# Layer norm feeding top-2 expert MLPs and a selective state-space scan

A Trainium2 kernel in raw Bass, and a series of changes to it. Each change is traced through the code, then its result is given.

Over eight batches of 512 tokens the vector engine normalises `x_sb` into `xn_st`, the tensor engine's `turn` transposes it through `bank[0]` and ScalarE's rescaled copy `xh_st` through `bank[1]`, and router logits collect in `bank[2]`. The `experts` loops then run gate, up and down matmuls for every expert and add the gated results into `acc`, which is `x_sb` itself. The scan phase loops over 16 states per batch: ScalarE forms `da`, Pool forms `dbuT`, the tensor engine transposes, and the vector engine scans and sums. While one batch is scanned, `front` prepares the next one in the banks `FB`, including a softplus split between ScalarE and Pool. Ordering between engines is by named semaphores, most of whose thresholds are computed from loop indices such as batch and state.

## The inputs

The reference program's inputs, by name, type and shape:

~~~text
L0_attn_x: float32 [8, 512, 128]
L0_attn_norm_w: float32 [128]
L0_attn_in_proj_w: float32 [512, 128]
L0_attn_conv_w: float32 [256, 1, 4]
L0_attn_conv_b: float32 [256]
L0_attn_x_proj_w: float32 [40, 256]
L0_attn_dt_proj_w: float32 [256, 8]
L0_attn_dt_proj_b: float32 [256]
L0_attn_A_log: float32 [256, 16]
L0_attn_D_param: float32 [256]
L0_attn_out_proj_w: float32 [128, 256]
L0_ffn_w_router: float32 [8, 128]
L0_ffn_w_gate: float32 [8, 128, 352]
L0_ffn_w_up: float32 [8, 128, 352]
L0_ffn_w_down: float32 [8, 352, 128]
~~~

## The kernel

This version passes the check below.

~~~python
import numpy as np
import concourse.bass as bass
from concourse import mybir
from contextlib import ExitStack
FP32 = mybir.dt.float32
ALU = mybir.AluOpType
ACT = mybir.ActivationFunctionType
AX = mybir.AxisListType
def build(nc, x, norm_w, w_in, conv_w, conv_b, x_proj, dt_proj, dt_b, a_log, d_par, w_out,
          w_router, w_gate, w_up, w_down, ident, rank8, out):
    P = 128
    NB, T, H = 8, 512, 128
    TT = T // P
    NT = NB * TT
    NH = 2
    C = NH * P
    S = 16
    K = conv_w.shape[0]
    R = dt_proj.shape[0]
    E, F = w_gate.shape[0], w_gate.shape[2]
    FC = [(0, 128), (128, 128), (256, F - 256)]
    LN_EPS = 1e-5
    RMS_EPS = float(np.finfo(np.float32).eps)
    ST_LN, ST_RMS, ST_NORM, ST_TOP = 7, 15, 20, 33
    ctx = ExitStack()
    with ctx:
        def sb(name, shape, dt=FP32):
            return ctx.enter_context(nc.sbuf_tensor(name, shape, dt))
        def sem(name):
            return ctx.enter_context(nc.semaphore(name))
        id_sb = sb("id_sb", [P, P])
        rank_sb = sb("rank_sb", [P, E])
        nw_sb = sb("nw_sb", [P, 1])
        win_sb = sb("win_sb", [P, NH * C])
        cw_sb = sb("cw_sb", [P, K, C])
        wk_sb = sb("wk_sb", [P, K, C])
        wz_sb = sb("wz_sb", [P, C])
        cb_sb = sb("cb_sb", [P, NH])
        xp_sb = sb("xp_sb", [P, NH, R + 2 * S])
        dtw_sb = sb("dtw_sb", [R, C])
        dtb_sb = sb("dtb_sb", [P, NH])
        a_sb = sb("a_sb", [P, NH, S])
        d_sb = sb("d_sb", [P, NH])
        wo_sb = sb("wo_sb", [P, NH, H])
        wr_sb = sb("wr_sb", [P, E])
        wg_sb = sb("wg_sb", [P, E, F])
        wu_sb = sb("wu_sb", [P, E, F])
        wd_sb = sb("wd_sb", [P, E, 3, H])
        x_sb = sb("x_sb", [P, NT, H])
        stat = sb("stat", [P, NT, 6])
        tmp = [sb(f"tmp{i}", [P, NT]) for i in range(4)]
        mean = sb("mean", [P, NT])
        rstd = sb("rstd", [P, NT])
        rms = sb("rms", [P, NT])
        xn_st = sb("xn_st", [P, TT, H])
        xh_st = sb("xh_st", [P, TT, H])
        xnT = sb("xnT", [P, NB * T])
        xhT = sb("xhT", [P, NB, T + K - 1])
        xnT_st = sb("xnT_st", [P, T])
        lg = sb("lg", [P, NT, E])
        oh1 = sb("oh1", [P, NT, E])
        oh2 = sb("oh2", [P, NT, E])
        key = sb("key", [P, NT, E])
        m1 = sb("m1", [P, NT])
        m2 = sb("m2", [P, NT])
        kk = sb("kk", [P, NT])
        p1 = sb("p1", [P, NT])
        p2 = sb("p2", [P, NT])
        gates = sb("gates", [P, NT, E])
        acc = x_sb
        sg = sb("sg", [P, 3, T])
        hT = sb("hT", [P, 3, T])
        u_sb = [sb(f"u_sb{i}", [P, NH, T]) for i in range(2)]
        zs_sb = [sb(f"zs_sb{i}", [P, NH, T]) for i in range(2)]
        delta = [sb(f"delta{i}", [P, NH, T]) for i in range(2)]
        duT = [sb(f"duT{i}", [P, TT, C]) for i in range(2)]
        bc_sb = [sb(f"bc_sb{i}", [P, TT, 2 * S]) for i in range(2)]
        dtr_sb = sb("dtr_sb", [R, T])
        sp_m = sb("sp_m", [P, NH, T])
        sp_a = sb("sp_a", [P, NH, T])
        sp_y = sb("sp_y", [P, NH, T])
        sp_l = sb("sp_l", [P, NH, T])
        sp_d = sb("sp_d", [P, NH, T])
        du = sb("du", [P, NH, T])
        dbuT = [sb(f"dbuT{i}", [P, TT, C]) for i in range(2)]
        parts = [xnT[:, i * NH * T:(i + 1) * NH * T].rearrange("p (a c) -> p a c", a=NH) for i in range(4)]
        da, h_sb = parts[0:2], parts[2:4]
        y_sb = sb("y_sb", [P, TT, C])
        g_sb = sb("g_sb", [P, NH, T])
        bank = [ctx.enter_context(nc.psum_tensor(f"bank{i}", [P, 512], FP32)) for i in range(8)]
        DBU = bank[0:2]
        HT = [bank[2 + q][:, :].rearrange("p (a c) -> p a c", a=2) for q in range(2)]
        FB = bank[4:6]
        names = """in_small in_taps in_x in_moe w_scaled a_ready stats_bn st rms_rt xn_w xh_w xn_pe xnT_a xnT_c xh_pe xhT_c
                   lgmm lg_c rt exp_rt rt_p x_pad acc_w g_mm u_mm sg_rdy ht_w y_mm ep_acc gates_rdy
                   dbuT_rdy dbu_rdy da_rdy h_rdy ht_rdy y_acc
                   xc_mm u_rdy dtr_mm dtr_rdy v_mm v_out bc_mm bc_rdy z_mm z_rdy sp_exp sp_ln
                   sp_pool delta_rdy du_rdy dut_mm dut_rdy yb_mm g_sum g_rdy o_mm o_rdy o_out pool_go""".split()
        s = {k: sem(k) for k in names}
        def wait(eng, name, val):
            if isinstance(val, int) and val <= 0:
                return
            eng.wait_ge(s[name], val)
        block = ctx.enter_context(nc.Block())
        x_v = x.rearrange("(n p) h -> p n h", p=P)
        out_v = out.rearrange("(n p) h -> p n h", p=P)
        SMALL = 16 * 12
        @block.sync
        def _(sp):
            for b in range(NB):
                sp.dma_start(x_sb[:, b * TT:(b + 1) * TT, :], x_v[:, b * TT:(b + 1) * TT, :]).then_inc(s["in_x"], 16)
            sp.dma_start(wg_sb[:, :, :], w_gate.rearrange("e h f -> h e f")).then_inc(s["in_moe"], 16)
            sp.dma_start(wu_sb[:, :, :], w_up.rearrange("e h f -> h e f")).then_inc(s["in_moe"], 16)
            for c, (f0, fn) in enumerate(FC):
                sp.dma_start(wd_sb[0:fn, :, c, :], w_down[:, f0:f0 + fn, :].rearrange("e f h -> f e h")).then_inc(s["in_moe"], 16)
            for b in range(NB):
                sp.wait_ge(s["o_rdy"], b + 1)
                sp.dma_start(out_v[:, b * TT:(b + 1) * TT, :], acc[:, b * TT:(b + 1) * TT, :]).then_inc(s["o_out"], 16)
            sp.wait_ge(s["o_out"], 16 * NB)
        @block.scalar
        def _(act):
            for dst, src in ((id_sb[:, :], ident), (rank_sb[:, :], rank8), (nw_sb[:, :], norm_w), (win_sb[:, :], w_in),
                             (cb_sb[:, :], conv_b), (dtb_sb[:, :], dt_b), (d_sb[:, :], d_par), (dtw_sb[:, :], dt_proj),
                             (wr_sb[:, :], w_router), (xp_sb[:, :, :], x_proj), (wo_sb[:, :, :], w_out),
                             (a_sb[:, :, :], a_log)):
                act.dma_start(dst, src).then_inc(s["in_small"], 16)
            act.wait_ge(s["in_small"], SMALL)
            nc.scalar.activation(a_sb[:, :, :], a_sb[:, :, :], ACT.Exp).then_inc(s["a_ready"], 1)
            act.wait_ge(s["st"], ST_LN)
            nc.scalar.activation(tmp[1][:, :], tmp[0][:, :], ACT.Sqrt).then_inc(s["rms_rt"], 1)
            act.wait_ge(s["st"], ST_RMS)
            nc.scalar.activation(tmp[1][:, :], tmp[0][:, :], ACT.Sqrt).then_inc(s["rms_rt"], 1)
            act.wait_ge(s["st"], ST_NORM)
            def rescale(b):
                act.wait_ge(s["xn_w"], b * TT + TT)
                wait(act, "xh_pe", b)
                for t in range(TT):
                    nc.scalar.activation(xh_st[:, t, :], xn_st[:, t, :], ACT.Copy,
                                         scale=rms[:, bass.ds(b * TT + t, 1)]).then_inc(s["xh_w"], 1)
                act.wait_ge(s["xn_pe"], b + 1)
                wait(act, "lgmm", TT * b)
                act.wait_ge(s["xnT_c"], b + 1)
                nc.scalar.activation(xnT_st[:, :], bank[0][:, :], ACT.Copy).then_inc(s["xnT_a"], 1)
                act.wait_ge(s["xh_pe"], b + 1)
                nc.scalar.activation(xhT[:, bass.ds(b, 1), K - 1:], bank[1][:, :], ACT.Copy).then_inc(s["xhT_c"], 1)
            rescale(0)
            with act.Fori(1, NB) as b:
                rescale(b)
            act.wait_ge(s["st"], ST_TOP)
            nc.scalar.activation(p2[:, :], kk[:, :], ACT.Exp).then_inc(s["exp_rt"], 1)
            def gate_silu(b):
                for e in range(E):
                    for c, (f0, fn) in enumerate(FC):
                        m = b * E + e
                        act.wait_ge(s["g_mm"], m * 3 + c + 1)
                        wait(act, "ht_w", 3 * (m - 1) + c + 1)
                        nc.scalar.activation(sg[0:fn, c, :], bank[c][0:fn, :], ACT.Silu).then_inc(s["sg_rdy"], 1)
            gate_silu(0)
            with act.Fori(1, NB) as b:
                gate_silu(b)
            def step(b, q, k, more):
                n = b * S + k
                for hf in range(NH):
                    wait(act, "h_rdy", 2 * (n - 2) + hf + 1)
                    if k == 0 and hf == 0:
                        act.wait_ge(s["delta_rdy"], b + 1)
                    nc.scalar.activation(da[k % 2][:, hf, :], delta[q][:, hf, :], ACT.Exp,
                                         scale=a_sb[:, hf, k:k + 1]).then_inc(s["da_rdy"], 1)
                if more:
                    front(b + 1, 1 - q, k)
            def front(b, q, k):
                if k == 4:
                    wait(act, "g_sum", 2 * (b - 1))
                    wait(act, "du_rdy", b - 1)
                    for hf in range(NH):
                        act.wait_ge(s["xc_mm"], 2 * b + hf + 1)
                        nc.scalar.activation(u_sb[q][:, hf, :], FB[hf][:, :], ACT.Silu,
                                             bias=cb_sb[:, hf:hf + 1]).then_inc(s["u_rdy"], 1)
                    act.wait_ge(s["dtr_mm"], b + 1)
                    nc.scalar.activation(dtr_sb[:, :], FB[0][0:R, :], ACT.Copy).then_inc(s["dtr_rdy"], 1)
                if k == 6:
                    wait(act, "delta_rdy", b)
                    for hf in range(NH):
                        act.wait_ge(s["v_mm"], 2 * b + hf + 1)
                        nc.scalar.activation(sp_m[:, hf, :], FB[1 - hf][:, :], ACT.Relu, bias=dtb_sb[:, hf:hf + 1])
                        nc.scalar.activation(sp_a[:, hf, :], FB[1 - hf][:, :], ACT.Abs,
                                             bias=dtb_sb[:, hf:hf + 1]).then_inc(s["v_out"], 1)
                    act.wait_ge(s["v_out"], 2 * b + 2)
                    nc.scalar.activation(sp_y[:, :, :], sp_a[:, :, :], ACT.Exp, scale=-1.0).then_inc(s["sp_exp"], 1)
                    act.wait_ge(s["sp_pool"], 4 * b + 1)
                    nc.scalar.activation(sp_l[:, :, :], sp_d[:, :, :], ACT.Ln).then_inc(s["sp_ln"], 1)
                if k == 7:
                    act.wait_ge(s["bc_mm"], b + 1)
                    nc.scalar.activation(bc_sb[q][:, :, :], FB[1][:, 0:TT * 2 * S].rearrange("p (t c) -> p t c", t=TT),
                                         ACT.Copy).then_inc(s["bc_rdy"], 1)
                if k == 9:
                    wait(act, "g_rdy", 2 * (b - 1))
                    for hf in range(NH):
                        act.wait_ge(s["z_mm"], 2 * b + hf + 1)
                        nc.scalar.activation(zs_sb[q][:, hf, :], FB[hf][:, :], ACT.Silu).then_inc(s["z_rdy"], 1)
                if k in (13, 14):
                    i = k - 13
                    act.wait_ge(s["dut_mm"], 2 * b + i + 1)
                    nc.scalar.activation(duT[q][:, 2 * i:2 * i + 2, :], FB[1 - i][:, :].rearrange("p (a c) -> p a c", a=2),
                                         ACT.Copy).then_inc(s["dut_rdy"], 1)
            for k in range(S):
                front(0, 0, k)
            act.wait_ge(s["y_mm"], NB * E)
            for k in range(S):
                step(0, 0, k, True)
            with act.Fori(0, (NB - 2) // 2) as j:
                for k in range(S):
                    step(2 * j + 1, 1, k, True)
                for k in range(S):
                    step(2 * j + 2, 0, k, True)
            for k in range(S):
                step(NB - 1, 1, k, False)
        @block.gpsimd
        def _(pool):
            with nc.allow_non_contiguous_dma(reason="taps over all partitions"):
                pool.dma_start(cw_sb[:, :, :].rearrange("p k c -> p (k c)"),
                               conv_w.rearrange("(a k) c -> a (k c)", a=1).to_broadcast([P, K * C])).then_inc(s["in_taps"], 16)
            nc.gpsimd.memset(xhT[:, :, 0:K - 1], 0.0).then_inc(s["x_pad"], 1)
            pool.wait_ge(s["in_small"], SMALL)
            pool.wait_ge(s["in_taps"], 16)
            pool.wait_ge(s["a_ready"], 1)
            nc.gpsimd.tensor_scalar(a_sb[:, :, :], a_sb[:, :, :], -1.0, 1.0, ALU.mult, ALU.mult).then_inc(s["w_scaled"], 1)
            nc.gpsimd.tensor_scalar(wz_sb[:, :], win_sb[:, C:2 * C], nw_sb[:, 0:1], 1.0, ALU.mult, ALU.mult).then_inc(s["w_scaled"], 1)
            nc.gpsimd.tensor_scalar(wk_sb[:, 0, :], win_sb[:, 0:C], nw_sb[:, 0:1], 1.0, ALU.mult, ALU.mult).then_inc(s["w_scaled"], 1)
            pool.wait_ge(s["w_scaled"], 3)
            for k in range(K - 1, -1, -1):
                nc.gpsimd.tensor_tensor(wk_sb[:, k, :], wk_sb[:, 0, :], cw_sb[:, k, :], ALU.mult).then_inc(s["w_scaled"], 1)
            with pool.Fori(0, NB) as b:
                pool.wait_ge(s["xn_w"], b * TT + TT)
                nc.gpsimd.tensor_tensor(acc[:, bass.ds(b * TT, TT), :], x_sb[:, bass.ds(b * TT, TT), :], xn_st[:, :, :],
                                        ALU.add).then_inc(s["acc_w"], 1)
            def step(b, q, k, more, back):
                n = b * S + k
                wait(pool, "dbu_rdy", 2 * (n - 1))
                if k == 0:
                    pool.wait_ge(s["dut_rdy"], 2 * b + 2)
                pool.sem_inc(s["pool_go"], 1)
                for t in range(TT):
                    last = nc.gpsimd.tensor_scalar(dbuT[k % 2][:, t, :], duT[q][:, t, :], bc_sb[q][:, t, k:k + 1], 1.0,
                                                   ALU.mult, ALU.mult)
                last.then_inc(s["dbuT_rdy"], 1)
                if back and k == 3:
                    gate(b - 1, 1 - q)
                if more:
                    front(b + 1, 1 - q, k)
            def gate(b, q):
                for hf in range(NH):
                    pool.wait_ge(s["g_sum"], 2 * b + hf + 1)
                    if hf == 0:
                        pool.wait_ge(s["z_rdy"], 2 * b + 2)
                    nc.gpsimd.tensor_tensor(g_sb[:, hf, :], g_sb[:, hf, :], zs_sb[q][:, hf, :], ALU.mult).then_inc(s["g_rdy"], 1)
            def front(b, q, k):
                if k == 6:
                    pool.wait_ge(s["sp_exp"], b + 1)
                    pool.sem_inc(s["pool_go"], 1)
                    nc.gpsimd.tensor_scalar(sp_d[:, :, :], sp_y[:, :, :], 1.0, 1.0, ALU.add, ALU.mult).then_inc(s["sp_pool"], 1)
                    pool.wait_ge(s["sp_pool"], 4 * b + 1)
                    pool.wait_ge(s["sp_ln"], b + 1)
                    pool.sem_inc(s["pool_go"], 1)
                    nc.gpsimd.tensor_scalar(sp_d[:, :, :], sp_d[:, :, :], -1.0, 1.0, ALU.add, ALU.mult).then_inc(s["sp_pool"], 1)
                    pool.wait_ge(s["sp_pool"], 4 * b + 2)
                    nc.gpsimd.tensor_tensor(sp_y[:, :, :], sp_y[:, :, :], sp_d[:, :, :], ALU.subtract).then_inc(s["sp_pool"], 1)
                if k == 7:
                    pool.wait_ge(s["sp_pool"], 4 * b + 3)
                    nc.gpsimd.tensor_tensor(sp_l[:, :, :], sp_l[:, :, :], sp_y[:, :, :], ALU.add).then_inc(s["sp_pool"], 1)
                if k == 8:
                    pool.wait_ge(s["sp_pool"], 4 * b + 4)
                    wait(pool, "da_rdy", 2 * S * (b - 1))
                    nc.gpsimd.tensor_tensor(delta[q][:, :, :], sp_l[:, :, :], sp_m[:, :, :], ALU.add).then_inc(s["delta_rdy"], 1)
                if k == 9:
                    pool.wait_ge(s["delta_rdy"], b + 1)
                    wait(pool, "dut_mm", 2 * b)
                    nc.gpsimd.tensor_tensor(du[:, :, :], delta[q][:, :, :], u_sb[q][:, :, :], ALU.mult).then_inc(s["du_rdy"], 1)
            for k in range(S):
                front(0, 0, k)
            for k in range(S):
                step(0, 0, k, True, False)
            with pool.Fori(0, (NB - 2) // 2) as j:
                for k in range(S):
                    step(2 * j + 1, 1, k, True, True)
                for k in range(S):
                    step(2 * j + 2, 0, k, True, True)
            for k in range(S):
                step(NB - 1, 1, k, False, True)
            gate(NB - 1, 1)
        @block.vector
        def _(dve):
            cnt = [0]
            def st(ins):
                cnt[0] += 1
                ins.then_inc(s["st"], 1)
                dve.wait_ge(s["st"], cnt[0])
            dve.wait_ge(s["in_x"], NB * 16)
            with dve.Fori(0, NB) as b:
                for t in range(TT):
                    nc.vector.bn_stats(stat[:, b * TT + t, :], x_sb[:, b * TT + t, :]).then_inc(s["stats_bn"], 1)
            dve.wait_ge(s["stats_bn"], NT)
            me, mo = stat[:, :, 1], stat[:, :, 4]
            var, v1, a, root = tmp[2], tmp[0], tmp[3], tmp[1]
            def inverse_root(dst, roots):
                dve.wait_ge(s["rms_rt"], roots)
                st(nc.vector.reciprocal(dst[:, :], root[:, :]))
                st(nc.vector.tensor_tensor(a[:, :], dst[:, :], dst[:, :], ALU.mult))
                st(nc.vector.tensor_tensor(a[:, :], a[:, :], v1[:, :], ALU.mult))
                st(nc.vector.tensor_scalar(a[:, :], a[:, :], -0.5, 1.5, ALU.mult, ALU.add))
                st(nc.vector.tensor_tensor(dst[:, :], dst[:, :], a[:, :], ALU.mult))
            st(nc.vector.tensor_tensor(mean[:, :], me, mo, ALU.add))
            st(nc.vector.tensor_tensor(a[:, :], me, mo, ALU.subtract))
            st(nc.vector.tensor_tensor(v1[:, :], stat[:, :, 2], stat[:, :, 5], ALU.add))
            st(nc.vector.tensor_scalar(mean[:, :], mean[:, :], 0.5, None, ALU.mult))
            st(nc.vector.scalar_tensor_tensor(a[:, :], a[:, :], 0.25, a[:, :], ALU.mult, ALU.mult))
            st(nc.vector.scalar_tensor_tensor(var[:, :], v1[:, :], 1.0 / H, a[:, :], ALU.mult, ALU.add))
            st(nc.vector.tensor_scalar(v1[:, :], var[:, :], LN_EPS, None, ALU.add))
            assert cnt[0] == ST_LN
            inverse_root(rstd, 1)
            st(nc.vector.tensor_tensor(a[:, :], rstd[:, :], rstd[:, :], ALU.mult))
            st(nc.vector.tensor_tensor(a[:, :], a[:, :], var[:, :], ALU.mult))
            st(nc.vector.tensor_scalar(v1[:, :], a[:, :], RMS_EPS, None, ALU.add))
            assert cnt[0] == ST_RMS
            inverse_root(rms, 2)
            def norm(b):
                wait(dve, "xh_w", TT * b)
                wait(dve, "acc_w", b)
                wait(dve, "xn_pe", b)
                for t in range(TT):
                    i = b * TT + t
                    nc.vector.tensor_scalar(xn_st[:, t, :], x_sb[:, bass.ds(i, 1), :], mean[:, bass.ds(i, 1)],
                                            rstd[:, bass.ds(i, 1)], ALU.subtract, ALU.mult).then_inc(s["xn_w"], 1)
                dve.wait_ge(s["xn_pe"], b + 1)
                nc.vector.tensor_copy(xnT[:, bass.ds(b * T, T)], bank[0][:, :]).then_inc(s["xnT_c"], 1)
            norm(0)
            with dve.Fori(1, NB) as b:
                norm(b)
            dve.wait_ge(s["lgmm"], NT)
            bcast = lambda v: v[:, :].unsqueeze(2).to_broadcast([P, NT, E])
            ranks = rank_sb[:, :].unsqueeze(1).to_broadcast([P, NT, E])
            dve.wait_ge(s["in_small"], SMALL)
            st(nc.vector.tensor_copy(lg[:, :, :].rearrange("p n e -> p (n e)"), bank[2][:, 0:NT * E]))
            for m, oh in ((m1, oh1), (m2, oh2)):
                st(nc.vector.tensor_reduce(m[:, :], lg[:, :, :], AX.X, ALU.max))
                st(nc.vector.tensor_tensor(key[:, :, :], lg[:, :, :], bcast(m), ALU.is_equal))
                st(nc.vector.tensor_tensor(key[:, :, :], key[:, :, :], ranks, ALU.mult))
                st(nc.vector.tensor_reduce(kk[:, :], key[:, :, :], AX.X, ALU.max))
                st(nc.vector.tensor_tensor(oh[:, :, :], bcast(kk), ranks, ALU.is_equal))
                if m is m1:
                    st(nc.vector.scalar_tensor_tensor(lg[:, :, :], oh[:, :, :], -3.0e38, lg[:, :, :], ALU.mult, ALU.add))
            st(nc.vector.tensor_tensor(kk[:, :], m2[:, :], m1[:, :], ALU.subtract))
            assert cnt[0] == ST_TOP
            dve.wait_ge(s["exp_rt"], 1)
            st(nc.vector.tensor_scalar(p1[:, :], p2[:, :], 1.0, None, ALU.add))
            st(nc.vector.reciprocal(p1[:, :], p1[:, :]))
            st(nc.vector.tensor_tensor(p2[:, :], p2[:, :], p1[:, :], ALU.mult))
            st(nc.vector.tensor_tensor(oh1[:, :, :], oh1[:, :, :], bcast(p1), ALU.mult))
            st(nc.vector.tensor_tensor(oh2[:, :, :], oh2[:, :, :], bcast(p2), ALU.mult))
            st(nc.vector.tensor_tensor(gates[:, :, :], oh1[:, :, :], oh2[:, :, :], ALU.add))
            dve.wait_ge(s["acc_w"], NB)
            def experts(b):
                for e in range(E):
                    m = b * E + e
                    for c, (f0, fn) in enumerate(FC):
                        dve.wait_ge(s["sg_rdy"], 3 * m + c + 1)
                        dve.wait_ge(s["u_mm"], 3 * m + c + 1)
                        if c == 0:
                            wait(dve, "y_mm", m)
                        nc.vector.tensor_tensor(hT[0:fn, c, :], sg[0:fn, c, :], bank[3 + c][0:fn, :],
                                                ALU.mult).then_inc(s["ht_w"], 1)
                    dve.wait_ge(s["y_mm"], m + 1)
                    wait(dve, "ep_acc", m * TT)
                    for t in range(TT):
                        i = b * TT + t
                        nc.vector.scalar_tensor_tensor(acc[:, bass.ds(i, 1), :], bank[6][:, t * H:(t + 1) * H],
                                                       gates[:, bass.ds(i, 1), e], acc[:, bass.ds(i, 1), :],
                                                       ALU.mult, ALU.add).then_inc(s["ep_acc"], 1)
            experts(0)
            with dve.Fori(1, NB) as b:
                experts(b)
            def scans(b, k):
                n = b * S + k
                for hf in range(NH):
                    dve.wait_ge(s["da_rdy"], 2 * n + hf + 1)
                    dve.wait_ge(s["dbu_rdy"], 2 * n + hf + 1)
                    if hf == 0:
                        wait(dve, "ht_rdy", 2 * (n - 1))
                    nc.vector.tensor_tensor_scan(h_sb[k % 2][:, hf, :], da[k % 2][:, hf, :], DBU[hf][:, :], 0.0,
                                                 ALU.mult, ALU.add).then_inc(s["h_rdy"], 1)
            def sums(b, q, k):
                n = b * S + k
                for t in range(TT):
                    if t % 2 == 0:
                        dve.wait_ge(s["ht_rdy"], 2 * n + t // 2 + 1)
                    ct = bc_sb[q][:, t, S + k:S + k + 1]
                    if k == 0:
                        if t == 0:
                            wait(dve, "yb_mm", 2 * b)
                        nc.vector.tensor_scalar(y_sb[:, t, :], HT[t // 2][:, t % 2, :], ct, None,
                                                ALU.mult).then_inc(s["y_acc"], 1)
                    else:
                        dve.wait_ge(s["y_acc"], TT * (n - 1) + t + 1)
                        nc.vector.scalar_tensor_tensor(y_sb[:, t, :], HT[t // 2][:, t % 2, :], ct, y_sb[:, t, :],
                                                       ALU.mult, ALU.add).then_inc(s["y_acc"], 1)
            def skip(b, q):
                wait(dve, "o_mm", b)
                for hf in range(NH):
                    dve.wait_ge(s["yb_mm"], 2 * b + hf + 1)
                    nc.vector.scalar_tensor_tensor(g_sb[:, hf, :], u_sb[q][:, hf, :], d_sb[:, hf:hf + 1], FB[hf][:, :],
                                                   ALU.mult, ALU.add).then_inc(s["g_sum"], 1)
            def store(b):
                dve.wait_ge(s["o_mm"], b + 1)
                a_b = acc[:, bass.ds(b * TT, TT), :]
                nc.vector.tensor_tensor(a_b, FB[0][:, :].rearrange("p (t c) -> p t c", t=TT), a_b,
                                        ALU.add).then_inc(s["o_rdy"], 1)
            def step(b, q, k, back):
                if back and k == 2:
                    skip(b - 1, 1 - q)
                scans(b, k)
                if k > 0:
                    sums(b, q, k - 1)
                elif back:
                    sums(b - 1, 1 - q, S - 1)
                if back and k == 10:
                    store(b - 1)
            dve.wait_ge(s["ep_acc"], NB * E * TT)
            for k in range(S):
                step(0, 0, k, False)
            with dve.Fori(0, (NB - 2) // 2) as j:
                for k in range(S):
                    step(2 * j + 1, 1, k, True)
                for k in range(S):
                    step(2 * j + 2, 0, k, True)
            for k in range(S):
                step(NB - 1, 1, k, True)
            sums(NB - 1, 1, S - 1)
            skip(NB - 1, 1)
            store(NB - 1)
        @block.tensor
        def _(pe):
            MM = nc.tensor.matmul
            pe.wait_ge(s["in_small"], SMALL)
            def turn(b):
                for t in range(TT):
                    pe.wait_ge(s["xn_w"], b * TT + t + 1)
                    if t == 0:
                        wait(pe, "xnT_a", b)
                    last = nc.tensor.transpose(bank[0][:, t * P:(t + 1) * P], xn_st[:, t, :], id_sb[:, :])
                last.then_inc(s["xn_pe"], 1)
                for t in range(TT):
                    pe.wait_ge(s["xh_w"], b * TT + t + 1)
                    if t == 0:
                        wait(pe, "xhT_c", b)
                    last = nc.tensor.transpose(bank[1][:, t * P:(t + 1) * P], xh_st[:, t, :], id_sb[:, :])
                last.then_inc(s["xh_pe"], 1)
                pe.wait_ge(s["xnT_a"], b + 1)
                for t in range(TT):
                    MM(bank[2][:, bass.ds((b * TT + t) * E, E)], xnT_st[:, t * P:(t + 1) * P], wr_sb[:, :],
                       start=True, stop=True).then_inc(s["lgmm"], 1)
            turn(0)
            with pe.Fori(1, NB) as b:
                turn(b)
            pe.wait_ge(s["in_moe"], 16 * 5)
            pe.wait_ge(s["xhT_c"], NB)
            pe.wait_ge(s["st"], ST_TOP)
            def experts(b):
                for e in range(E):
                    m = b * E + e
                    for c, (f0, fn) in enumerate(FC):
                        rhs = xnT[:, bass.ds(b * T, T)]
                        wait(pe, "ht_w", 3 * (m - 1) + c + 1)
                        MM(bank[c][0:fn, :], wg_sb[:, e, f0:f0 + fn], rhs, start=True, stop=True).then_inc(s["g_mm"], 1)
                        MM(bank[3 + c][0:fn, :], wu_sb[:, e, f0:f0 + fn], rhs, start=True, stop=True).then_inc(s["u_mm"], 1)
                    pe.wait_ge(s["ht_w"], 3 * m + 3)
                    wait(pe, "ep_acc", m * TT)
                    for t in range(TT):
                        for c, (f0, fn) in enumerate(FC):
                            last = MM(bank[6][:, t * H:(t + 1) * H], hT[0:fn, c, t * P:(t + 1) * P], wd_sb[0:fn, e, c, :],
                                      start=(c == 0), stop=(c == 2))
                    last.then_inc(s["y_mm"], 1)
            experts(0)
            with pe.Fori(1, NB) as b:
                experts(b)
            def dbu_turn(b, k):
                n = b * S + k
                pe.wait_ge(s["dbuT_rdy"], n + 1)
                for hf in range(NH):
                    wait(pe, "h_rdy", 2 * (n - 1) + hf + 1)
                    for t in range(TT):
                        last = nc.tensor.transpose(DBU[hf][:, t * P:(t + 1) * P], dbuT[k % 2][:, t, hf * P:(hf + 1) * P], id_sb[:, :])
                    last.then_inc(s["dbu_rdy"], 1)
            def h_turn(b, k):
                n = b * S + k
                pe.wait_ge(s["h_rdy"], 2 * n + 2)
                for i in range(2):
                    wait(pe, "y_acc", TT * (n - 1) + 2 * i + 2)
                    for t in (2 * i, 2 * i + 1):
                        for hf in range(NH):
                            last = nc.tensor.transpose(HT[i][:, t % 2, hf * P:(hf + 1) * P], h_sb[k % 2][:, hf, t * P:(t + 1) * P], id_sb[:, :])
                    last.then_inc(s["ht_rdy"], 1)
            def front(b, q, k):
                if k in (2, 3):
                    hf = k - 2
                    if not isinstance(b, int) or b > 1:
                        pe.wait_ge(s["g_sum"], 2 * (b - 2) + hf + 1)
                    for tap in range(K):
                        last = MM(FB[hf][:, :], wk_sb[:, tap, hf * P:(hf + 1) * P], xhT[:, bass.ds(b, 1), tap:tap + T],
                                  start=(tap == 0), stop=(tap == K - 1))
                    last.then_inc(s["xc_mm"], 1)
                if k == 4:
                    pe.wait_ge(s["u_rdy"], 2 * b + 2)
                    for hf in range(NH):
                        last = MM(FB[0][0:R, :], xp_sb[:, hf, 0:R], u_sb[q][:, hf, :], start=(hf == 0), stop=(hf == 1))
                    last.then_inc(s["dtr_mm"], 1)
                if k in (5, 6):
                    hf = k - 5
                    pe.wait_ge(s["dtr_rdy"], b + 1)
                    MM(FB[1 - hf][:, :], dtw_sb[:, hf * P:(hf + 1) * P], dtr_sb[:, :], start=True, stop=True).then_inc(s["v_mm"], 1)
                if k == 6:
                    pe.wait_ge(s["v_out"], 2 * b + 1)
                    for t in range(TT):
                        for hf in range(NH):
                            last = MM(FB[1][:, t * 2 * S:(t + 1) * 2 * S], u_sb[q][:, hf, t * P:(t + 1) * P], xp_sb[:, hf, R:],
                                      start=(hf == 0), stop=(hf == 1))
                    last.then_inc(s["bc_mm"], 1)
                if k in (7, 8):
                    hf = k - 7
                    if hf == 0:
                        pe.wait_ge(s["v_out"], 2 * b + 2)
                    else:
                        pe.wait_ge(s["bc_rdy"], b + 1)
                    MM(FB[hf][:, :], wz_sb[:, hf * P:(hf + 1) * P], xhT[:, bass.ds(b, 1), K - 1:], start=True,
                       stop=True).then_inc(s["z_mm"], 1)
                if k in (13, 14):
                    i = k - 13
                    pe.wait_ge(s["du_rdy"], b + 1)
                    if i == 0:
                        pe.wait_ge(s["z_rdy"], 2 * b + 2)
                    else:
                        wait(pe, "o_rdy", b - 1)
                    for t in (2 * i, 2 * i + 1):
                        for hf in range(NH):
                            last = nc.tensor.transpose(FB[1 - i][:, (t % 2) * C + hf * P:(t % 2) * C + (hf + 1) * P],
                                                       du[:, hf, t * P:(t + 1) * P], id_sb[:, :])
                    last.then_inc(s["dut_mm"], 1)
            def y_turn(b):
                pe.wait_ge(s["y_acc"], TT * S * (b + 1))
                if not isinstance(b, int) or b < NB - 1:
                    pe.wait_ge(s["dut_rdy"], 2 * b + 4)
                for hf in range(NH):
                    for t in range(TT):
                        last = nc.tensor.transpose(FB[hf][:, t * P:(t + 1) * P], y_sb[:, t, hf * P:(hf + 1) * P], id_sb[:, :])
                    last.then_inc(s["yb_mm"], 1)
            def project(b):
                pe.wait_ge(s["g_rdy"], 2 * b + 2)
                if not isinstance(b, int) or b < NB - 1:
                    pe.wait_ge(s["g_sum"], 2 * b + 2)
                for t in range(TT):
                    for hf in range(NH):
                        last = MM(FB[0][:, t * H:(t + 1) * H], g_sb[:, hf, t * P:(t + 1) * P], wo_sb[:, hf, :],
                                  start=(hf == 0), stop=(hf == 1))
                last.then_inc(s["o_mm"], 1)
            def step(b, q, k, more, back):
                dbu_turn(b, k)
                if back and k == 1:
                    y_turn(b - 1)
                if k > 0:
                    h_turn(b, k - 1)
                elif back:
                    h_turn(b - 1, S - 1)
                if more:
                    front(b + 1, 1 - q, k)
                if back and k == 9:
                    if more:
                        pe.wait_ge(s["z_rdy"], 2 * b + 3)
                    project(b - 1)
            pe.wait_ge(s["w_scaled"], 7)
            pe.wait_ge(s["xhT_c"], NB)
            pe.wait_ge(s["x_pad"], 1)
            for k in range(S):
                front(0, 0, k)
            for k in range(S):
                step(0, 0, k, True, False)
            with pe.Fori(0, (NB - 2) // 2) as j:
                for k in range(S):
                    step(2 * j + 1, 1, k, True, True)
                for k in range(S):
                    step(2 * j + 2, 0, k, True, True)
            for k in range(S):
                step(NB - 1, 1, k, False, True)
            h_turn(NB - 1, S - 1)
            y_turn(NB - 1)
            project(NB - 1)
_IN = ["x", "norm_w", "w_in", "conv_w", "conv_b", "x_proj", "dt_proj", "dt_b", "a_log", "d_par", "w_out",
       "w_router", "w_gate", "w_up", "w_down", "ident", "rank8"]
def kernel(L0_attn_x, L0_attn_norm_w, L0_attn_in_proj_w, L0_attn_conv_w, L0_attn_conv_b, L0_attn_x_proj_w,
           L0_attn_dt_proj_w, L0_attn_dt_proj_b, L0_attn_A_log, L0_attn_D_param, L0_attn_out_proj_w,
           L0_ffn_w_router, L0_ffn_w_gate, L0_ffn_w_up, L0_ffn_w_down):
    import concourse.bacc as bacc
    from concourse.bass_utils import run_bass_kernel_spmd
    def halves(a):
        a = np.asarray(a)
        return a.reshape(2, 128, -1).transpose(1, 0, 2)
    arrays = {
        "x": np.asarray(L0_attn_x).reshape(4096, 128),
        "norm_w": np.asarray(L0_attn_norm_w).reshape(128, 1),
        "w_in": np.asarray(L0_attn_in_proj_w).T,
        "conv_w": np.asarray(L0_attn_conv_w)[:, 0, :].T,
        "conv_b": halves(L0_attn_conv_b)[:, :, 0],
        "x_proj": halves(np.asarray(L0_attn_x_proj_w).T),
        "dt_proj": np.asarray(L0_attn_dt_proj_w).T,
        "dt_b": halves(L0_attn_dt_proj_b)[:, :, 0],
        "a_log": halves(L0_attn_A_log),
        "d_par": halves(L0_attn_D_param)[:, :, 0],
        "w_out": halves(np.asarray(L0_attn_out_proj_w).T),
        "w_router": np.asarray(L0_ffn_w_router).T,
        "w_gate": np.asarray(L0_ffn_w_gate),
        "w_up": np.asarray(L0_ffn_w_up),
        "w_down": np.asarray(L0_ffn_w_down),
        "ident": np.eye(128, dtype=np.float32),
        "rank8": np.tile(8.0 - np.arange(8, dtype=np.float32), (128, 1)),
    }
    nc = bacc.Bacc("TRN2", target_bir_lowering=False, num_devices=1)
    sent, args = {}, []
    for name in _IN:
        a = np.ascontiguousarray(arrays[name])
        sent[f"in_{name}"] = a
        args.append(nc.dram_tensor(f"in_{name}", a.shape, mybir.dt.from_np(a.dtype), kind="ExternalInput").ap())
    out = nc.dram_tensor("out", (4096, 128), FP32, kind="ExternalOutput").ap()
    build(nc, *args, out)
    r = run_bass_kernel_spmd(nc, [sent], core_ids=[0])
    return r.results[0]["out"].reshape(8, 512, 128)
~~~

## The check

Each version is built for the chip and then run in the instruction-level simulator with its race detector on. The run must end, and the outputs must be finite and agree with the reference within bounds. A version can fail by a data race (a PSUM bank conflict among them), a semaphore race, a deadlock, NaN or inf, wrong values, a read of memory that it has not written, or a refusal by the build. The simulator fills memory that was never written with NaN and refuses most reads of bytes that still belong to an earlier tile.

## Change 1, to the kernel above

~~~diff
--- before.py
+++ after.py
@@ -187,8 +187,8 @@
                                              bias=dtb_sb[:, hf:hf + 1]).then_inc(s["v_out"], 1)
                     act.wait_ge(s["v_out"], 2 * b + 2)
                     nc.scalar.activation(sp_y[:, :, :], sp_a[:, :, :], ACT.Exp, scale=-1.0).then_inc(s["sp_exp"], 1)
-                    act.wait_ge(s["sp_pool"], 4 * b + 1)
-                    nc.scalar.activation(sp_l[:, :, :], sp_d[:, :, :], ACT.Ln).then_inc(s["sp_ln"], 1)
+                    act.wait_ge(s["sp_exp"], b + 1)
+                    nc.scalar.activation(sp_l[:, :, :], sp_y[:, :, :], ACT.Ln, bias=1.0).then_inc(s["sp_ln"], 1)
                 if k == 7:
                     act.wait_ge(s["bc_mm"], b + 1)
                     nc.scalar.activation(bc_sb[q][:, :, :], FB[1][:, 0:TT * 2 * S].rearrange("p (t c) -> p t c", t=TT),
@@ -258,18 +258,15 @@
                 if k == 6:
                     pool.wait_ge(s["sp_exp"], b + 1)
                     pool.sem_inc(s["pool_go"], 1)
-                    nc.gpsimd.tensor_scalar(sp_d[:, :, :], sp_y[:, :, :], 1.0, 1.0, ALU.add, ALU.mult).then_inc(s["sp_pool"], 1)
-                    pool.wait_ge(s["sp_pool"], 4 * b + 1)
+                    nc.gpsimd.tensor_scalar(sp_d[:, :, :], sp_y[:, :, :], 1.0, -1.0, ALU.add, ALU.add).then_inc(s["sp_pool"], 1)
+                    pool.wait_ge(s["sp_pool"], 3 * b + 1)
                     pool.wait_ge(s["sp_ln"], b + 1)
-                    pool.sem_inc(s["pool_go"], 1)
-                    nc.gpsimd.tensor_scalar(sp_d[:, :, :], sp_d[:, :, :], -1.0, 1.0, ALU.add, ALU.mult).then_inc(s["sp_pool"], 1)
-                    pool.wait_ge(s["sp_pool"], 4 * b + 2)
                     nc.gpsimd.tensor_tensor(sp_y[:, :, :], sp_y[:, :, :], sp_d[:, :, :], ALU.subtract).then_inc(s["sp_pool"], 1)
                 if k == 7:
-                    pool.wait_ge(s["sp_pool"], 4 * b + 3)
+                    pool.wait_ge(s["sp_pool"], 3 * b + 2)
                     nc.gpsimd.tensor_tensor(sp_l[:, :, :], sp_l[:, :, :], sp_y[:, :, :], ALU.add).then_inc(s["sp_pool"], 1)
                 if k == 8:
-                    pool.wait_ge(s["sp_pool"], 4 * b + 4)
+                    pool.wait_ge(s["sp_pool"], 3 * b + 3)
                     wait(pool, "da_rdy", 2 * S * (b - 1))
                     nc.gpsimd.tensor_tensor(delta[q][:, :, :], sp_l[:, :, :], sp_m[:, :, :], ALU.add).then_inc(s["delta_rdy"], 1)
                 if k == 9:
@@ -502,8 +499,7 @@
             def front(b, q, k):
                 if k in (2, 3):
                     hf = k - 2
-                    if not isinstance(b, int) or b > 1:
-                        pe.wait_ge(s["g_sum"], 2 * (b - 2) + hf + 1)
+                    wait(pe, "g_sum", 2 * (b - 1) + hf + 1 if not isinstance(b, int) or b > 1 else 0)
                     for tap in range(K):
                         last = MM(FB[hf][:, :], wk_sb[:, tap, hf * P:(hf + 1) * P], xhT[:, bass.ds(b, 1), tap:tap + T],
                                   start=(tap == 0), stop=(tap == K - 1))
~~~

The change has ScalarE compute `Ln` from `sp_y` with a bias of 1.0, reduces Pool's correction to three `sp_pool` increments per batch, and raises the `g_sum` threshold in the tensor engine's `front`. Two things are to be checked: whether each `sp_pool` threshold matches the increments that precede it, and whether `g_sum` can reach `2 * (b - 1) + hf + 1` without work queued behind that wait.

Per batch Pool's `front` adds to `sp_pool` three times: the merged `tensor_scalar` into `sp_d`, the subtraction into `sp_y`, the addition into `sp_l`. The instructions that follow them wait for `3 * b + 1`, `3 * b + 2` and `3 * b + 3`, so each wait names the increment just before it. Pool's subtraction also waits for `sp_ln`, after `Ln` has read `sp_y`. This place holds.

`g_sum` rises only in the vector engine's `skip`, twice per batch, and batch 0's `skip` runs in batch 1 at `k == 2`. There the tensor engine's `dbu_turn(1, 2)` brings `dbu_rdy` to 2 * 19 = 38, and then `front(2, 0, 2)` asks `g_sum` for 2 * 1 + 0 + 1 = 3.

Batch 0's `skip` supplies 2. The third increment is batch 1's `skip`, in batch 2, behind `scans(1, 3)`. That scan needs `dbu_rdy` at 2 * 19 + 1 = 39, which `dbu_turn(1, 3)` provides, and that call is queued behind the `g_sum` wait. Each engine waits for the other.

Verdict: it deadlocks.

Result: the version deadlocked.

~~~text
DeadlockException: Deadlock detected!
simulate(): machine quiescent with 6 timeline(s) still parked — deadlock:
  Core 0: PE waits for DVE, DVE waits for PE.
  The program has branches, so an instruction said to be still to come may never run.
  Core 0: PE is stuck at I-7321 (FusedRegOps, just before kernel.py:504): g_sum (Sem154) is 2 and must be >= 3. DVE I-2912 (TensorScalarPtr, kernel.py:407) adds 1 on each pass of its loop, and DVE is stuck in that loop at I-2960; 7 more instructions would add to it.
  Core 0: DVE is stuck at I-2960 (EventSemaphore, just before kernel.py:386): dbu_rdy (Sem131) is 38 and must be >= 39. PE I-5300 (Matmult, kernel.py:488) adds 1 on each pass of its loop, and PE is stuck in that loop at I-7321; 95 more instructions would add to it.
[cut]
~~~

## Change 2, to the kernel above

~~~diff
--- before.py
+++ after.py
@@ -187,8 +187,8 @@
                                              bias=dtb_sb[:, hf:hf + 1]).then_inc(s["v_out"], 1)
                     act.wait_ge(s["v_out"], 2 * b + 2)
                     nc.scalar.activation(sp_y[:, :, :], sp_a[:, :, :], ACT.Exp, scale=-1.0).then_inc(s["sp_exp"], 1)
-                    act.wait_ge(s["sp_pool"], 4 * b + 1)
-                    nc.scalar.activation(sp_l[:, :, :], sp_d[:, :, :], ACT.Ln).then_inc(s["sp_ln"], 1)
+                    act.wait_ge(s["sp_exp"], b + 1)
+                    nc.scalar.activation(sp_l[:, :, :], sp_y[:, :, :], ACT.Ln, bias=1.0).then_inc(s["sp_ln"], 1)
                 if k == 7:
                     act.wait_ge(s["bc_mm"], b + 1)
                     nc.scalar.activation(bc_sb[q][:, :, :], FB[1][:, 0:TT * 2 * S].rearrange("p (t c) -> p t c", t=TT),
@@ -258,18 +258,15 @@
                 if k == 6:
                     pool.wait_ge(s["sp_exp"], b + 1)
                     pool.sem_inc(s["pool_go"], 1)
-                    nc.gpsimd.tensor_scalar(sp_d[:, :, :], sp_y[:, :, :], 1.0, 1.0, ALU.add, ALU.mult).then_inc(s["sp_pool"], 1)
-                    pool.wait_ge(s["sp_pool"], 4 * b + 1)
+                    nc.gpsimd.tensor_scalar(sp_d[:, :, :], sp_y[:, :, :], 1.0, -1.0, ALU.add, ALU.add).then_inc(s["sp_pool"], 1)
+                    pool.wait_ge(s["sp_pool"], 3 * b + 1)
                     pool.wait_ge(s["sp_ln"], b + 1)
-                    pool.sem_inc(s["pool_go"], 1)
-                    nc.gpsimd.tensor_scalar(sp_d[:, :, :], sp_d[:, :, :], -1.0, 1.0, ALU.add, ALU.mult).then_inc(s["sp_pool"], 1)
-                    pool.wait_ge(s["sp_pool"], 4 * b + 2)
                     nc.gpsimd.tensor_tensor(sp_y[:, :, :], sp_y[:, :, :], sp_d[:, :, :], ALU.subtract).then_inc(s["sp_pool"], 1)
                 if k == 7:
-                    pool.wait_ge(s["sp_pool"], 4 * b + 3)
+                    pool.wait_ge(s["sp_pool"], 3 * b + 2)
                     nc.gpsimd.tensor_tensor(sp_l[:, :, :], sp_l[:, :, :], sp_y[:, :, :], ALU.add).then_inc(s["sp_pool"], 1)
                 if k == 8:
-                    pool.wait_ge(s["sp_pool"], 4 * b + 4)
+                    pool.wait_ge(s["sp_pool"], 3 * b + 3)
                     wait(pool, "da_rdy", 2 * S * (b - 1))
                     nc.gpsimd.tensor_tensor(delta[q][:, :, :], sp_l[:, :, :], sp_m[:, :, :], ALU.add).then_inc(s["delta_rdy"], 1)
                 if k == 9:
@@ -462,7 +459,6 @@
             with pe.Fori(1, NB) as b:
                 turn(b)
             pe.wait_ge(s["in_moe"], 16 * 5)
-            pe.wait_ge(s["xhT_c"], NB)
             pe.wait_ge(s["st"], ST_TOP)
             def experts(b):
                 for e in range(E):
@@ -502,8 +498,7 @@
             def front(b, q, k):
                 if k in (2, 3):
                     hf = k - 2
-                    if not isinstance(b, int) or b > 1:
-                        pe.wait_ge(s["g_sum"], 2 * (b - 2) + hf + 1)
+                    wait(pe, "g_sum", 2 * (b - 1) + hf + 1 if not isinstance(b, int) or b > 1 else 0)
                     for tap in range(K):
                         last = MM(FB[hf][:, :], wk_sb[:, tap, hf * P:(hf + 1) * P], xhT[:, bass.ds(b, 1), tap:tap + T],
                                   start=(tap == 0), stop=(tap == K - 1))
~~~

The change feeds `Ln` from `sp_y` with a bias, shortens Pool's correction, drops the `xhT_c` wait before `experts`, and raises the `g_sum` threshold in the tensor engine's `front`. Two things are to be checked: whether ScalarE's last read of `bank[1]` in `rescale` is ordered before `experts` writes it, and whether `g_sum` can reach its new threshold without work queued behind that wait.

ScalarE's last read of `bank[1]` before `gate_silu` is the copy into `xhT` that ends `rescale(7)` and adds to `xhT_c`. The copy before it fills `xnT_st` from `bank[0]` and adds to `xnT_a`. In `turn(7)` the tensor engine waits for `xnT_a` at 8, which vouches for that earlier copy and not for the later one. Its next waits are `in_moe` and `st` at 33. The vector engine reaches 33 from `lgmm`, whose matmuls depend on `xnT_a`, so `st` says nothing of the `xhT` copy either.

In `experts(0)` with `e == 0`, `c == 1`, the `ht_w` threshold is 3 * (0 - 1) + 2 = -1, so `wait` returns at once and the gate matmul writes `bank[1]` on all 128 partitions. Nothing orders it after ScalarE's read, the pairing that the Trainium skill's page "PSUM — Partial Sum Buffer" says the hardware does not arbitrate.

The new `g_sum` wait is a second fault: in `front(2, 0, 2)` it needs 3, while the third increment lies behind `scans(1, 3)`, which needs the tensor engine's later `dbu_turn(1, 3)`. `experts` comes earlier, so the race is met first.

Verdict: it fails with a data race.

Result: the version failed with a data race.

~~~text
PsumBankConflict: PSUM bank conflict (core 0): PE WRITE(bank1) and the earlier Activation READ(bank1) both use PSUM bank 1, partitions 0-31, and nothing orders them: the earlier instruction is Activation instruction #63 and engine PE is only synchronized with Activation instructions through #62. Two engines may not access one 2048-byte PSUM bank within the same 32-partition quadrant at the same time, reads included and whether or not their bytes overlap (here partitions 0-127 on Activation and 0-127 on PE): the bank is one single-ported RAM per partition and the hardware does not arbitrate. On trn2 the NEFF runs to completion and NRT reports TRAINIUM_NC_ERROR_TYPE_PSUM_COLLISION (NRT_EXEC_COMPLETED_WITH_ERR, code 1004), a colliding read can return corrupted data and a colliding Activation or DVE write is mostly dropped; measured for every pairing of a PE write, an Activation read or write and a DVE read or write in one block, clean across quadrants and across banks. Order the two with a semaphore wait, or put them on different banks. (neuron-cc's scheduler fences such pairs, in a pass concourse does not run; Tile serializes the accesses to each PSUM bank.)
[cut]
~~~

## Change 3, to the kernel above

~~~diff
--- before.py
+++ after.py
@@ -187,8 +187,8 @@
                                              bias=dtb_sb[:, hf:hf + 1]).then_inc(s["v_out"], 1)
                     act.wait_ge(s["v_out"], 2 * b + 2)
                     nc.scalar.activation(sp_y[:, :, :], sp_a[:, :, :], ACT.Exp, scale=-1.0).then_inc(s["sp_exp"], 1)
-                    act.wait_ge(s["sp_pool"], 4 * b + 1)
-                    nc.scalar.activation(sp_l[:, :, :], sp_d[:, :, :], ACT.Ln).then_inc(s["sp_ln"], 1)
+                    act.wait_ge(s["sp_exp"], b + 1)
+                    nc.scalar.activation(sp_l[:, :, :], sp_y[:, :, :], ACT.Ln, bias=1.0).then_inc(s["sp_ln"], 1)
                 if k == 7:
                     act.wait_ge(s["bc_mm"], b + 1)
                     nc.scalar.activation(bc_sb[q][:, :, :], FB[1][:, 0:TT * 2 * S].rearrange("p (t c) -> p t c", t=TT),
@@ -258,18 +258,15 @@
                 if k == 6:
                     pool.wait_ge(s["sp_exp"], b + 1)
                     pool.sem_inc(s["pool_go"], 1)
-                    nc.gpsimd.tensor_scalar(sp_d[:, :, :], sp_y[:, :, :], 1.0, 1.0, ALU.add, ALU.mult).then_inc(s["sp_pool"], 1)
-                    pool.wait_ge(s["sp_pool"], 4 * b + 1)
+                    nc.gpsimd.tensor_scalar(sp_d[:, :, :], sp_y[:, :, :], 1.0, -1.0, ALU.add, ALU.add).then_inc(s["sp_pool"], 1)
+                    pool.wait_ge(s["sp_pool"], 3 * b + 1)
                     pool.wait_ge(s["sp_ln"], b + 1)
-                    pool.sem_inc(s["pool_go"], 1)
-                    nc.gpsimd.tensor_scalar(sp_d[:, :, :], sp_d[:, :, :], -1.0, 1.0, ALU.add, ALU.mult).then_inc(s["sp_pool"], 1)
-                    pool.wait_ge(s["sp_pool"], 4 * b + 2)
                     nc.gpsimd.tensor_tensor(sp_y[:, :, :], sp_y[:, :, :], sp_d[:, :, :], ALU.subtract).then_inc(s["sp_pool"], 1)
                 if k == 7:
-                    pool.wait_ge(s["sp_pool"], 4 * b + 3)
+                    pool.wait_ge(s["sp_pool"], 3 * b + 2)
                     nc.gpsimd.tensor_tensor(sp_l[:, :, :], sp_l[:, :, :], sp_y[:, :, :], ALU.add).then_inc(s["sp_pool"], 1)
                 if k == 8:
-                    pool.wait_ge(s["sp_pool"], 4 * b + 4)
+                    pool.wait_ge(s["sp_pool"], 3 * b + 3)
                     wait(pool, "da_rdy", 2 * S * (b - 1))
                     nc.gpsimd.tensor_tensor(delta[q][:, :, :], sp_l[:, :, :], sp_m[:, :, :], ALU.add).then_inc(s["delta_rdy"], 1)
                 if k == 9:
~~~

The change has ScalarE compute `Ln` from `sp_y` with a bias of 1.0 and merges Pool's two `sp_d` instructions into one, with three `sp_pool` increments per batch. Two things are to be checked: whether the merged `sp_d` still yields the rounding correction that `sp_l` needs, and whether every `sp_pool` threshold names the increment of the instruction whose result is read next.

Pool's merged instruction computes `sp_y` plus 1.0, then plus -1.0. The Trainium skill's page "GPSIMD Engine Reference" has ordinary elementwise work done in fp32, so the first add rounds the sum and the second subtracts 1 from that rounded sum. ScalarE forms its argument with scale 1 and `bias=1.0`; the page "ScalarE activation tables: per-element evaluation and per-set limits" gives one fp32 fused multiply-add, hence the same rounded sum. `sp_y` minus `sp_d` is therefore the rounding error of the value that `Ln` took, as the correction requires.

Per batch `sp_pool` gains three: `sp_d`, the difference in `sp_y`, the corrected `sp_l`. The waits `3 * b + 1`, `3 * b + 2` and `3 * b + 3` stand before the subtraction, the addition and the `delta` write, each reading what that increment announced.

`Ln` waits for `sp_exp` at `b + 1`, and Pool overwrites `sp_y` only after `sp_ln` at `b + 1`. The next batch's `Exp` and `Ln` follow `wait(act, "delta_rdy", b)`, when Pool has finished with both buffers. Every reuse is ordered.

Verdict: it passes the check.

Result: the version passed the check.

## Change 4, on top of change 3

~~~diff
--- before.py
+++ after.py
@@ -442,7 +442,7 @@
                 for t in range(TT):
                     pe.wait_ge(s["xn_w"], b * TT + t + 1)
                     if t == 0:
-                        wait(pe, "xnT_a", b)
+                        wait(pe, "xnT_c", 2 * b)
                     last = nc.tensor.transpose(bank[0][:, t * P:(t + 1) * P], xn_st[:, t, :], id_sb[:, :])
                 last.then_inc(s["xn_pe"], 1)
                 for t in range(TT):
~~~

The change replaces the wait on `xnT_a` for `b` with a wait on `xnT_c` for `2 * b` before `turn` transposes into `bank[0]`. Two things are to be checked: whether ScalarE's copy of `bank[0]` into `xnT_st` is ordered before the next transposes overwrite it, and whether `xnT_c` can reach `2 * b` from increments that do not depend on this `turn`.

In `turn(b - 1)` the tensor engine runs `pe.wait_ge(s["xnT_a"], b + 1)`, which there means `b`, before the logit matmuls. ScalarE adds to `xnT_a` on the copy of `bank[0]` into `xnT_st`, and that copy itself waited for the vector engine's `xnT_c`. Both readers of `bank[0]` are thus done before the queue reaches `turn(b)`, and the first place holds without the replaced line.

`xnT_c` gains one per batch, on the `tensor_copy` in `norm`. `turn(0)` asks for 0 and passes, and `norm(0)` brings the count to 1. `turn(1)` then asks for 2 * 1 = 2 before its first transpose into `bank[0]`.

The second increment is the copy in `norm(1)`. The vector engine has written the four `xn_st` tiles of batch 1, so `xn_w` is 8, and stands at `dve.wait_ge(s["xn_pe"], b + 1)`, needing 2. `xn_pe` is 1, from `turn(0)`. Its second increment sits on the last transpose of `turn(1)` into `bank[0]`, behind the `xnT_c` wait. The tensor engine waits for the copy and the copy waits for the transposes.

Verdict: it deadlocks.

Result: the version deadlocked.

~~~text
DeadlockException: Deadlock detected!
simulate(): machine quiescent with 7 timeline(s) still parked — deadlock:
  Core 0: PE waits for DVE, DVE waits for PE.
  The program has branches, so an instruction said to be still to come may never run.
  Core 0: PE is stuck at I-4323 (Matmult, kernel.py:446): xnT_c (Sem113) is 1 and must be >= 2. DVE I-1931 (TensorCopy, kernel.py:332) would add 1, but comes 1 instruction after I-7191, where DVE is stuck.
  Core 0: DVE is stuck at I-7191 (FusedRegOps, just before kernel.py:332): xn_pe (Sem111) is 1 and must be >= 2. PE I-4335 (Matmult, kernel.py:446) would add 1, but comes 6 instructions after I-4323, where PE is stuck.
[cut]
~~~

## Change 5, to the kernel above

~~~diff
--- before.py
+++ after.py
@@ -187,8 +187,8 @@
                                              bias=dtb_sb[:, hf:hf + 1]).then_inc(s["v_out"], 1)
                     act.wait_ge(s["v_out"], 2 * b + 2)
                     nc.scalar.activation(sp_y[:, :, :], sp_a[:, :, :], ACT.Exp, scale=-1.0).then_inc(s["sp_exp"], 1)
-                    act.wait_ge(s["sp_pool"], 4 * b + 1)
-                    nc.scalar.activation(sp_l[:, :, :], sp_d[:, :, :], ACT.Ln).then_inc(s["sp_ln"], 1)
+                    act.wait_ge(s["sp_exp"], b + 1)
+                    nc.scalar.activation(sp_l[:, :, :], sp_y[:, :, :], ACT.Ln, bias=1.0).then_inc(s["sp_ln"], 1)
                 if k == 7:
                     act.wait_ge(s["bc_mm"], b + 1)
                     nc.scalar.activation(bc_sb[q][:, :, :], FB[1][:, 0:TT * 2 * S].rearrange("p (t c) -> p t c", t=TT),
~~~

The change has ScalarE compute `Ln` from `sp_y` with a bias of 1.0 after waiting on `sp_exp` instead of `sp_pool`, leaving Pool's instructions as they are. Two things are to be checked: whether Pool's subtraction into `sp_y` is ordered after `Ln` has read it, and whether the correction built from `sp_d` matches the sum that `Ln` now forms itself.

`Exp` writes `sp_y` and adds to `sp_exp`; ScalarE waits for `sp_exp` at `b + 1`, so `Ln` reads a finished `sp_y`. Pool's first instruction in `front` also only reads `sp_y`. The subtraction that overwrites it comes after `pool.wait_ge(s["sp_ln"], b + 1)` in Pool's program, and `sp_ln` is added to by `Ln` itself. The next batch's `Exp` follows `wait(act, "delta_rdy", b)`, and Pool writes `delta` only after `sp_pool` at `4 * b + 4`, which covers its last read of `sp_y`.

Pool still stores `sp_y` + 1 rounded to fp32 in `sp_d`, subtracts 1, and takes the result from `sp_y`. ScalarE applies scale and bias as one fused multiply-add with a single rounding, so with scale 1 and `bias=1.0` the argument of `Ln` is the same rounded sum. The correction added to `sp_l` matches.

Pool's four increments per batch are untouched and its own waits `4 * b + 1` to `4 * b + 4` still name them. Between `Exp` and `Ln` ScalarE no longer waits for Pool, so Pool's wait on `sp_ln` closes no circle.

Verdict: it passes the check.

Result: the version passed the check.
